# Matmul timing estimate that drives the interleaving of queued Vector and Scalar work in the two-layer graph kernel

A Trainium2 kernel in Tile, reviewed for correctness before it was run.

## The reference

~~~python
import numpy as np
import jax
import jax.numpy as jnp
def _softmax(x, axis=-1):
    return jax.nn.softmax(x, axis=axis)
def _gelu(x):
    return jax.nn.gelu(x, approximate=True)
def _silu(x):
    return jax.nn.silu(x)
def _sigmoid(x):
    return jax.nn.sigmoid(x)
def _layernorm(x, axis=-1, eps=1e-5):
    m = jnp.mean(x, axis=axis, keepdims=True)
    v = jnp.var(x, axis=axis, keepdims=True)
    return (x - m) / jnp.sqrt(v + eps)
def _scatter_add(tgt, idx, src, axis=0):
    return tgt.at[idx].add(src)
def _segment_sum(src, seg, n):
    return jax.ops.segment_sum(src, seg, n)
kernel_name = 'mk_adj_resnorm_d2_adj_512_bfedf4'
def setup_inputs(seed: int = 0):
    np.random.seed(seed)
    _w = jnp.asarray
    def _rec_inputs():
        import jax
        import jax.numpy as jnp
        _gk = jax.random.key(seed)
        x = -0.0003929 + 0.9999 * jax.random.normal(jax.random.fold_in(_gk, 1), (64, 256, 512), jnp.float32)
        _a = jax.random.bernoulli(jax.random.fold_in(_gk, 2), 0.125, (64, 256, 256))
        _a = jnp.logical_or(_a, jnp.swapaxes(_a, -1, -2))
        _a = jnp.logical_or(_a, jnp.eye(256, dtype=bool))
        _af = _a.astype(jnp.float32)
        _af = _af * jax.random.uniform(jax.random.fold_in(_gk, 3), (64, 256, 256), jnp.float32, 0.05, 1)
        adj = _af
        _nm = jnp.ones((64, 256), dtype=bool)
        nodemask = jnp.where(_nm, 1.0, 0.0).astype(jnp.float32)
        return x, adj, nodemask
    x, adj, nodemask = _rec_inputs()
    def _L0_gnn_setup():
        import jax, jax.numpy as jnp
        import numpy as np
        EPS = 1e-06
        key = jax.random.key(seed)
        k1, k2, k3 = jax.random.split(key, 3)
        B, N, F, O = (8, 4096, 512, 512)
        x = jax.random.normal(k1, (B, N, F), dtype=jnp.float32)
        adj = jax.random.uniform(k2, (B, N, N), dtype=jnp.float32)
        W = jax.random.normal(k3, (O, 2 * F), dtype=jnp.float32) * (1.0 / np.sqrt(2 * F))
        return {'x': x, 'adj': adj, 'W': W}
    _L0_gnn_all = _L0_gnn_setup()
    _L0_gnn_in = {k: v for k, v in _L0_gnn_all.items() if k in ('W', )}
    del _L0_gnn_all
    def _L1_gnn_setup():
        import jax, jax.numpy as jnp
        import numpy as np
        B, N, IN_DIM, ATT_DIM = (2, 8192, 512, 512)
        key = jax.random.key(seed)
        k1, k2, k3, k4 = jax.random.split(key, 4)
        X = jax.random.normal(k1, (B, N, IN_DIM), dtype=jnp.float32)
        adj = jax.random.uniform(k2, (B, N, N), dtype=jnp.float32)
        mask = jnp.ones((B, N), dtype=jnp.float32)
        Wqk = jax.random.normal(k3, (IN_DIM, 2 * ATT_DIM), dtype=jnp.float32) / np.sqrt(IN_DIM)
        Wv = jax.random.normal(k4, (IN_DIM, IN_DIM), dtype=jnp.float32) / np.sqrt(IN_DIM)
        return {'X': X, 'adj': adj, 'mask': mask, 'Wqk': Wqk, 'Wv': Wv}
    _L1_gnn_all = _L1_gnn_setup()
    _L1_gnn_in = {k: v for k, v in _L1_gnn_all.items() if k in ('Wqk', 'Wv', )}
    del _L1_gnn_all
    return {
        "x": x,
        "adj": adj,
        "nodemask": nodemask,
        "L0_gnn_W": _L0_gnn_in["W"],
        "L1_gnn_Wqk": _L1_gnn_in["Wqk"],
        "L1_gnn_Wv": _L1_gnn_in["Wv"],
    }
def reference(x, adj, nodemask, L0_gnn_W, L1_gnn_Wqk, L1_gnn_Wv):
    import jax
    import jax.numpy as jnp
    def _L0_gnn_ref(x, adj, W):
        import jax, jax.numpy as jnp
        import numpy as np
        EPS = 1e-06
        deg = jnp.sum(adj, axis=-1, keepdims=True)
        agg = jnp.einsum('bij,bjf->bif', adj, x) / jnp.maximum(deg, EPS)
        cat = jnp.concatenate([x, agg], axis=2)
        out = jnp.einsum('bnf,of->bno', cat, W)
        return jax.nn.relu(out)
    def _L1_gnn_ref(X, adj, mask, Wqk, Wv):
        import jax, jax.numpy as jnp
        import numpy as np
        B, N, IN_DIM, ATT_DIM = (2, 8192, 512, 512)
        qk = X @ Wqk
        q, k = jnp.split(qk, 2, axis=-1)
        v = X @ Wv
        att_dim = q.shape[-1]
        inv_scale = 1.0 / jnp.sqrt(jnp.float32(att_dim))
        k_m = k * mask[:, :, None]
        agg = jnp.einsum('bij,bjd->bid', adj, k_m)
        w = inv_scale * mask * jnp.einsum('bid,bid->bi', q, agg)
        L = jax.nn.softmax(w, axis=1)[:, :, None] * v
        return L
    x = _layernorm(x + _L0_gnn_ref(x, adj, L0_gnn_W), axis=-1)
    x = _layernorm(x + _L1_gnn_ref(x, adj, nodemask, L1_gnn_Wqk, L1_gnn_Wv), axis=-1)
    return x
~~~

## The kernel before

This version deadlocked:

~~~text
DeadlockException: Deadlock detected!
Tile adj_996 (needed by I-997, InstDMACopy from kernel.py::111) is waiting for a slot of tag 'adj' (without tag= or offset=, a tile's tag is its name) of pool 'pool' (bufs=2); all of that tag's slots are held by adj_370, adj_661.
Tile v_915 (needed by I-929, InstTensorCopy from kernel.py::42) is waiting for a slot of tag 'v' (without tag= or offset=, a tile's tag is its name) of pool 'late' (bufs=2); all of that tag's slots are held by v_582, v_583.
If the tiles on a line above must be live at the same time, raise bufs= for their tag or give some of them another tag.
  line 647, in kernel: with tile.TileContext(nc) as tc:
~~~

~~~python
from collections import deque
from contextlib import ExitStack
import concourse.bass as bass
import concourse.tile as tile
from concourse import mybir
from concourse._compat import with_exitstack
from concourse.masks import make_identity
F32 = mybir.dt.float32
BF16 = mybir.dt.bfloat16
AF = mybir.ActivationFunctionType
OP = mybir.AluOpType
AX = mybir.AxisListType
P = 128
Q = 32
DEG_EPS = 1e-6
LN_EPS = 1e-5
A11, A21, A12, A22 = ((u, v) for u in range(2) for v in range(2))
S1, S2, S3, S4 = range(4)
class Side:
    def __init__(self, pool, name):
        self.pool, self.name = pool, name
        self.a = pool.tile([P, 2, 2, 2, 2, P], F32, name=name)
        self.s = self.i = None
    def open_sums(self):
        self.s = self.pool.tile([P, 2, 4, 2, P], F32, name=self.name + "_s")
        self.i = self.pool.tile([P, 4, 3, P], F32, name=self.name + "_i")
    def block(self, s, ks):
        return self.s[:, ks, s] if isinstance(s, int) else self.a[:, ks, s[0], :, s[1]]
    def chunk(self, s, k, e):
        return self.s[:, k, s, e] if isinstance(s, int) else self.a[:, k, s[0], e, s[1]]
    def first_row(self, k, e):
        return self.a[:, k, :, e, 0]
class InOrder:
    def __init__(self, tc, engine, clock, cost):
        self.tc, self.engine, self.clock, self.cost, self.free = tc, engine, clock, cost, 0.0
    def __getattr__(self, name):
        def do(out, *args, **kwargs):
            size = 1
            for n in out.shape[1:]:
                size *= n
            self.free = max(self.free, self.clock[0]) + self.cost(name, size)
            return self.tc.keep_in_program_order(getattr(self.engine, name)(out, *args, **kwargs))
        return do
@with_exitstack
def resnorm_kernel(
    ctx: ExitStack,
    tc: tile.TileContext,
    x: bass.AP,
    x_t: bass.AP,
    adj: bass.AP,
    adj_t: bass.AP,
    mask_t: bass.AP,
    w_t: bass.AP,
    wqk_t: bass.AP,
    wv: bass.AP,
    out: bass.AP,
):
    nc = tc.nc
    B, N, F = x.shape
    A = wqk_t.shape[0] // 2
    NT, NF, NA = N // P, F // P, A // P
    H, HF = NF // 2, F // 2
    NP = B // 2
    assert NT == 2 and NF == 4 and B % 2 == 0
    inv_scale = 1.0 / float(A) ** 0.5
    nc.scalar.preload_act_table_set("natural_log_exp_and_others")
    const = ctx.enter_context(tc.tile_pool(name="const", bufs=1))
    pool = ctx.enter_context(tc.tile_pool(name="pool", bufs=1))
    small = ctx.enter_context(tc.tile_pool(name="small", bufs=4))
    psum = ctx.enter_context(tc.tile_pool(name="psum", bufs=1, space=bass.MemoryType.PSUM))
    dram = ctx.enter_context(tc.tile_pool(name="dram", bufs=2, space=bass.MemoryType.DRAM))
    banks = [[psum.tile([P, F], F32, name=f"bank{2 * n + k}") for k in range(2)] for n in range(4)]
    (adjs, rows, xs, Xs, rdegs, sumsA, sumsM, owns, ys, zs, aggs, vs, x1Ts, scores, columns, rows_d, rows_w,
     probs) = ({} for _ in range(18))
    clock, chains = [0.0], []
    vec = InOrder(tc, nc.vector, clock, lambda name, n: 0.07 + n / 960)
    act = InOrder(tc, nc.scalar, clock,
                  lambda name, n: 0.07 + n / 1200 if name == "copy" else 0.2 + n / 1000)
    gp = InOrder(tc, nc.gpsimd, clock, lambda name, n: 0.0)
    room = {vec: 0.4, act: 0.3}
    def queue(rank, name, *steps):
        chains.append((rank, name, [clock[0]], deque(steps)))
        chains.sort(key=lambda c: c[0])
    def step(chain):
        _, _, ready, steps = chain
        eng, work = steps.popleft()
        work()
        ready[0] = eng.free + 0.3 if steps and steps[0][0] is not eng else 0.0
        if not steps:
            chains.remove(chain)
    def tick():
        while True:
            for c in list(chains):
                if c[2][0] <= clock[0] and c[3][0][0].free <= clock[0] + room[c[3][0][0]]:
                    step(c)
                    break
            else:
                return
    def flush(*names):
        for c in list(chains):
            while c in chains and (not names or c[1] in names):
                step(c)
    def run(order, **units):
        for name in order.split():
            units[name].pop(0)()
    places = [None]
    def mm(ps, a, b, start=False):
        tc.keep_in_program_order(nc.tensor.matmul(ps, a, b, start=start, stop=True, skip_group_check=True))
        clock[0] += 0.43 if tuple(ps.shape[1:]) == (F,) else 0.215
    def first(out, in_):
        return tc.keep_in_program_order(nc.sync.dma_start(out, in_))
    send = first
    def load_adj(j):
        adjs[j] = pool.tile([P, 2, NT, N], F32, name="adj", bufs=2)
        for k in range(2):
            first(adjs[j][:, k], adj_t[2 * j + k].rearrange("(t p) i -> p t i", p=P))
    def load_rows(j):
        rows[j] = pool.tile([P, 2 * NT * F], F32, name="turn")[:, :2 * NT * N].rearrange(
            "p (k t n) -> p k t n", k=2, t=NT)
        for k in range(2):
            first(rows[j][:, k], adj[2 * j + k].rearrange("(t p) j -> p t j", p=P))
    def load_x(j):
        xs[j] = pool.tile([P, 2, NT, F], F32, name="x")
        for k in range(2):
            first(xs[j][:, k], x[2 * j + k].rearrange("(t p) f -> p t f", p=P))
    def load_xT(j):
        Xs[j] = Side(pool, "xT")
        for k in range(2):
            first(Xs[j].a[:, k].rearrange("p h e t n -> p (h e) (t n)"),
                   x_t[2 * j + k].rearrange("(c p) n -> p c n", p=P))
    w0 = const.tile([P, 2 * NF, F], F32, name="w0")
    w1 = const.tile([P, 2 * NF, F], F32, name="w1")
    setup = ExitStack()
    sp = setup.enter_context(tc.tile_pool(name="setup", bufs=1))
    wqk = sp.tile([P, 2 * NA, F], F32, name="wqk")
    for a in range(NA):
        src = wqk_t.rearrange("(h a p) f -> a p h f", p=P, h=2)[a]
        first(wqk.rearrange("p (h a) f -> a p h f", h=2)[a], src)
    w0_of = w_t.rearrange("(k h p) o -> k p h o", p=P, h=H)
    for k in (0, 2):
        first(w0[:, k * H:(k + 1) * H, :], w0_of[k])
    load_xT(0)
    for k in (3, 1):
        first(w0[:, k * H:(k + 1) * H, :], w0_of[k])
    load_adj(0)
    load_rows(0)
    load_x(0)
    mask_sb = const.tile([P, B, NT], F32, name="mask_sb")
    first(mask_sb, mask_t)
    first(w1[:, NF:, :], wv.rearrange("(c p) o -> p c o", p=P))
    ident = const.tile([P, P], F32, name="ident")
    make_identity(nc, ident)
    eps = const.tile([P, 1], F32, name="eps")
    vec.memset(eps, LN_EPS)
    wide = [const.tile([P, Q], F32, name=f"wide{k}") for k in (0, 1)]
    for w in wide:
        vec.memset(w, 0.0)
    ones = const.tile([1, P], BF16, name="ones")
    vec.memset(ones, 1.0)
    def fill(pair):
        for k in range(2):
            mm(pair[k].rearrange("p (a n) -> p a n", n=P), ones,
               ones[:, None, :].to_broadcast([1, F // P, P]), start=True)
    for pair in banks:
        fill(pair)
    def weight_product(c, ps):
        def unit(a):
            def go():
                mm(ps, wqk[:, a, c * P:(c + 1) * P], wqk[:, NA + a, :], start=(a == 0))
                if a == NA - 1:
                    act.copy(w1[:, c, :], ps)
                tick()
            return go
        return [unit(a) for a in range(NA)]
    def weight_sums(w, name, do):
        b11, b21, b12, b22 = (w[:, k * H:(k + 1) * H, :] for k in range(4))
        t1, t2, t4 = (const.tile([P, H, F], F32, name=f"{name}{k}") for k in (1, 2, 4))
        it = const.tile([P, 3, 3, HF], F32, name=f"{name}i")
        sides = {"B22": b22, "T2": t2, "T3": b12, "T4": t4}
        sub = lambda *args: do(lambda: vec.tensor_sub(*args))
        sub(t1, b12, b11)
        sub(t2, b22, t1)
        sub(b12, b22, b12)
        sub(t4, b21, t2)
        both = w[:, :NF, :].rearrange("p (h e) f -> p h e f", h=2)
        for b, k in ((both, slice(0, 2)), (t1[:, None], slice(2, 3))):
            c11, c12, c21, c22 = (b[:, :, e, h * HF:(h + 1) * HF] for e in range(2) for h in range(2))
            i1, i2, i4 = (it[:, r, k] for r in range(3))
            sub(i1, c12, c11)
            sub(i2, c22, i1)
            sub(c12, c22, c12)
            sub(i4, c21, i2)
        for n, (p, b) in enumerate((("P1", b11), ("P2", b21), ("P5", t1))):
            sides[p] = {"B11": b[:, 0, :HF], "B21": b[:, 1, :HF], "B22": b[:, 1, HF:], "T3": b[:, 0, HF:],
                        "T1": it[:, 0, n], "T2": it[:, 1, n], "T4": it[:, 2, n]}
        return sides
    def outer_sums(X, eng, ks=slice(0, 2)):
        if X.s is None:
            X.open_sums()
        a = lambda s: X.block(s, ks)
        return [(eng, lambda: eng.tensor_add(a(S1), a(A21), a(A22))),
                (eng, lambda: eng.tensor_sub(a(S2), a(S1), a(A11))),
                (eng, lambda: eng.tensor_sub(a(S3), a(A11), a(A21))),
                (eng, lambda: eng.tensor_sub(a(S4), a(A12), a(S2)))]
    def run_now(steps):
        for _, work in steps:
            work()
    def inner_sums(X, eng, part):
        if X.s is None:
            X.open_sums()
        ks, b = ((slice(0, 2), X.first_row), (slice(2, 3), lambda k, e: X.s[:, k, S1:S1 + 1, e]))[part]
        a11, a12, a21, a22 = (b(k, e) for k in range(2) for e in range(2))
        i = [X.i[:, r, ks] for r in range(4)]
        for to, op, c, d in ((i[0], OP.add, a21, a22), (i[1], OP.subtract, i[0], a11),
                             (i[2], OP.subtract, a11, a21), (i[3], OP.subtract, a12, i[1])):
            eng.tensor_tensor(to, c, d, op=op)
    def adj_sums(j):
        a, s = adjs[j], pool.tile([P, 4, 2, P], F32, name="sa", bufs=2)
        a11, a21, a12, a22 = (a[:, :, t, h * P:(h + 1) * P] for t in range(2) for h in range(2))
        gp.tensor_add(s[:, 0], a21, a22)
        gp.tensor_sub(s[:, 1], s[:, 0], a11)
        gp.tensor_sub(s[:, 2], a11, a21)
        gp.tensor_sub(s[:, 3], a12, s[:, 1])
        return {"A11": a11, "A12": a12, "A22": a22, "S1": s[:, 0], "S2": s[:, 1], "S3": s[:, 2], "S4": s[:, 3]}
    def mask_adj(j):
        def mask(k, t):
            act.activation(adjs[j][:, k, t], adjs[j][:, k, t], AF.Copy,
                           scale=mask_sb[:, 2 * j + k, t:t + 1])
        queue(4, "mask", *[(act, lambda k=k, t=t: mask(k, t)) for k in range(2) for t in range(NT)])
    def degrees(j):
        deg = small.tile([P, 2, NT], F32, name="deg")
        rdeg = rdegs[j] = small.tile([P, 2, NT], F32, name="rdeg")
        r = rows.pop(j)
        def degree(k, t):
            act.activation(r[:, k, t], r[:, k, t], AF.Copy, accum_out=deg[:, k, t:t + 1])
        def invert():
            vec.tensor_scalar(rdeg, deg, DEG_EPS, None, op0=OP.max)
            vec.reciprocal(rdeg, rdeg)
        queue(3, "degrees", *[(act, lambda k=k, t=t: degree(k, t)) for k in range(2) for t in range(NT)],
              (vec, invert))
    def inner(p, X, sides, w, q, done=lambda fifth: None):
        n, block = {"P1": (0, A11), "P2": (1, A12), "P5": (2, S1)}[p]
        b = sides[p]
        s = lambda r: X.i[:, r, n]
        lo, hi = w[:, :HF], w[:, HF:]
        fifth = []
        def first_two():
            mm(hi, s(0), b["T1"], start=True)
            mm(lo, X.chunk(block, 0, 0), b["B11"])
            act.copy(q[0][:, :HF], lo)
            tick()
        def second():
            mm(lo, s(1), b["T2"])
            act.copy(q[0][:, HF:], lo)
            tick()
        def third():
            mm(lo, s(2), b["T3"])
            act.copy(q[1].rearrange("p (h f) -> p h f", h=2),
                           lo[:, None, :].to_broadcast([P, 2, HF]))
            fifth.append(small.tile([P, HF], F32, name="fifth", bufs=3))
            act.copy(fifth[0], hi)
            mm(q[0][:, :HF], X.chunk(block, 0, 1), b["B21"])
            tick()
        def last_two():
            mm(q[1][:, :HF], X.chunk(block, 1, 1), b["T4"])
            mm(q[0][:, HF:], s(3), b["B22"])
            if p != "P2":
                for k in range(2):
                    vec.tensor_add(q[k][:, HF:], q[k][:, HF:], fifth[0])
            done(fifth[0])
            tick()
        return [first_two, second, third, last_two]
    def add_fifth(to, fifth):
        return vec.tensor_add(to, to, fifth[:, None, :].to_broadcast([P, 2, HF]))
    def outer(ps, k, X, slot, b, done=None):
        def unit(e):
            def go():
                mm(ps[k], X.chunk(slot, k, e), b[:, e])
                if e == H - 1 and done:
                    done(k)
                tick()
            return go
        return [unit(e) for e in range(H)]
    def sums_T(val):
        b11, b12, b21, b22 = (val[:, :, t, h * HF:(h + 1) * HF] for t in range(NT) for h in range(2))
        tv = pool.tile([P, 4, 2, HF], F32, name="tv")
        t1, t2, t3, t4 = (tv[:, r] for r in range(4))
        vec.tensor_sub(t1, b12, b11)
        vec.tensor_sub(t2, b22, t1)
        vec.tensor_sub(t3, b22, b12)
        vec.tensor_sub(t4, b21, t2)
        return {"B11": b11, "B21": b21, "B22": b22, "T1": t1, "T2": t2, "T3": t3, "T4": t4}
    def gather(a, w, dst, u, p5, p2):
        r11, r12, r21, r22 = (dst[:, :, t, h * HF:(h + 1) * HF] for t in range(NT) for h in range(2))
        def twice(ps, s, b, start=True):
            for k in range(2):
                mm(ps[:, k * HF:(k + 1) * HF], a[s][:, k], w[b][:, k], start=start and k == 0)
        def of(ps):
            return ps.rearrange("p (k f) -> p k f", k=2)
        def u1():
            twice(u, "A11", "B11")
            act.copy(r11, of(u))
            tick()
        def g2():
            twice(p2, "A12", "B21")
            vec.tensor_add(r11, of(p2), r11)
            tick()
        def g5():
            twice(p5, "S1", "T1")
            tick()
        def u2():
            twice(u, "S2", "T2", start=False)
            act.copy(r12, of(u))
            tick()
        def u3():
            twice(u, "S3", "T3", start=False)
            act.copy(r22, of(u))
            vec.tensor_add(r22, of(p5), r22)
            tick()
        def g3():
            twice(p5, "S4", "B22", start=False)
            vec.tensor_add(r12, of(p5), r12)
            tick()
        def u4():
            twice(u, "A22", "T4", start=False)
            act.copy(r21, of(u))
            tick()
        return dict(a=[u1], b=[g2], c=[g5], d=[u2], e=[u3], f=[g3], g=[u4])
    def layer_norm(src, mv, n):
        rstd, shift = (small.tile([P, n], F32, name=x) for x in ("rstd", "shift"))
        def stats(t):
            st = small.tile([P, 6], F32, name="st")
            vec.bn_stats(st, src[:, t])
            vec.bn_aggr(mv[:, t], st)
        def factor():
            act.activation(rstd, mv[:, :, 1], AF.Ln, bias=eps)
            act.activation(rstd, rstd, AF.Exp, scale=-0.5)
        def shifts():
            vec.scalar_tensor_tensor(shift, mv[:, :, 0], -1.0, rstd, op0=OP.mult, op1=OP.mult)
        def scale(t):
            act.activation(src[:, t], src[:, t], AF.Identity, bias=shift[:, t:t + 1], scale=rstd[:, t:t + 1])
        return [(vec, lambda t=t: stats(t)) for t in range(n)], [(act, factor), (vec, shifts)] + [
            (act, lambda t=t: scale(t)) for t in range(n)]
    def norm0(j):
        own, z, rdeg = owns[j], zs.pop(j), rdegs.pop(j)
        x1Ts[j] = Side(pool, "x1T")
        sq = []
        def scaled(k, t):
            o = own[:, k, t]
            vec.scalar_tensor_tensor(o, z[:, k, t], rdeg[:, k, t:t + 1], o, op0=OP.mult, op1=OP.add)
        def residual(k, t):
            o = own[:, k, t]
            vec.scalar_tensor_tensor(o, o, 0.0, xs[j][:, k, t], op0=OP.max, op1=OP.add)
        def turn(k, t):
            if not sq:
                sq.append(pool.tile([P, 2 * NT * F], F32, name="turn").rearrange(
                    "p (b k c t q) -> p b k c t q", b=P // Q, k=2, c=NF, t=NT))
            vec.transpose(sq[0][:, :, k, :, t].rearrange("p b c q -> p c b q"), own[:, k, t])
        def place(r):
            to = x1Ts[j].a.rearrange("f k h e t (a q) -> f (k h e t) a q", q=Q)
            for n in r:
                a, b = n // (P // Q), n % (P // Q)
                send(to[b * Q:(b + 1) * Q, :, a],
                     sq[0][a * Q:(a + 1) * Q, b].rearrange("p k c t q -> p (k c t) q"))
        places[0] = place
        for k in range(2):
            mv = small.tile([P, NT, 2], F32, name="mv")
            stats, scale = layer_norm(own[:, k], mv, NT)
            work = []
            for t in range(NT):
                work += [(vec, lambda k=k, t=t: scaled(k, t)), (vec, lambda k=k, t=t: residual(k, t)), stats[t]]
            turns = [(vec, lambda k=k, t=t: turn(k, t)) for t in range(NT)] if j < NP - 1 else []
            queue(1, "norm", *work, *scale, *turns)
    def scale_scores(j, to):
        vec.scalar_tensor_tensor(to, scores.pop(j), inv_scale, mask_sb[:, 2 * j:2 * j + 2, :],
                                       op0=OP.mult, op1=OP.mult)
    def send_scores(j):
        w = columns[j] = wide[j % 2]
        scale_scores(j, w[:, :2 * NT].rearrange("p (k t) -> p k t", k=2))
        turned = small.tile([P, Q], F32, name="turned", bufs=2)
        vec.transpose(turned, w)
        d = rows_d[j] = dram.tile([P, Q], F32, name="d")
        send(d, turned)
    def fetch_scores(j):
        row = rows_w[j] = small.tile([P, P // Q, 2 * NT * Q], F32, name="row", bufs=1)
        d = rows_d.pop(j).rearrange("(a c) q -> a c q", c=Q)[:, :2 * NT, :]
        send(row, d.rearrange("a c q -> a (c q)").partition_broadcast(P))
    def softmax(j):
        w, row = columns.pop(j), rows_w.pop(j)
        top, total = (small.tile([P, 2], F32, name=x) for x in ("top", "total"))
        rk = row.rearrange("p a (k c) -> p k a c", k=2)
        p = probs[j] = small.tile([P, 2, NT], F32, name="probs", bufs=2)
        def exp(k):
            act.activation(rk[:, k], rk[:, k], AF.Exp, bias=top[:, k:k + 1], accum_out=total[:, k:k + 1])
            act.activation(p[:, k], w[:, k * NT:(k + 1) * NT], AF.Exp, bias=top[:, k:k + 1])
        def divide():
            vec.reciprocal(total, total)
            vec.tensor_tensor(p, p, total[:, :, None].to_broadcast([P, 2, NT]), op=OP.mult)
            finish(j)
        queue(0, "softmax", (vec, lambda: vec.reduce_max(top, rk, axis=AX.XY, negate=True)),
              (act, lambda: exp(0)), (act, lambda: exp(1)), (vec, divide))
    def finish(j):
        v, x1 = vs[j], owns.pop(j)
        def add(k, t):
            vec.scalar_tensor_tensor(v[k][:, t], v[k][:, t], probs[j][:, k, t:t + 1], x1[:, k, t],
                                     op0=OP.mult, op1=OP.add)
        def last(k, scale):
            scale()
            first(out[2 * j + k].rearrange("(t p) f -> p t f", p=P), v[k])
        for k in range(2):
            mv = small.tile([P, NT, 2], F32, name="mv")
            stats, scale = layer_norm(v[k], mv, NT)
            work = []
            for t in range(NT):
                work += [(vec, lambda k=k, t=t: add(k, t)), stats[t]]
            queue(2, "finish", *work, *scale[:-1], (act, lambda k=k, scale=scale: last(k, scale[-1][1])))
    def turn_last(X, x1, k, ps):
        for t in range(NT):
            for c in range(NF):
                tc.keep_in_program_order(
                    nc.tensor.transpose(ps[t][:, c * P:(c + 1) * P], x1[:, k, t, c * P:(c + 1) * P], ident))
            copy = act.copy if t else vec.tensor_copy
            copy(X.a[:, k, :, :, t].rearrange("p h e m -> p (h e) m"), ps[t].rearrange("p (c m) -> p c m", c=NF))
    def softmax_last(j, k, w, ps):
        wr = ps[0][:1, :N]
        for t in range(NT):
            tc.keep_in_program_order(nc.tensor.transpose(wr[:, t * P:(t + 1) * P], w[:, k, t:t + 1], ident))
        top = small.tile([1, 1], F32, name="top1", bufs=2)
        vec.reduce_max(top, wr, axis=AX.X, negate=True)
        e = small.tile([P, HF], F32, name="fifth", bufs=3)[:1]
        total = small.tile([1, 1], F32, name="total1", bufs=2)
        act.activation(e, wr, AF.Exp, bias=top, accum_out=total)
        vec.reciprocal(total, total)
        vec.tensor_scalar(e, e, total, None, op0=OP.mult)
        for t in range(NT):
            tc.keep_in_program_order(
                nc.tensor.transpose(ps[1][:, t:t + 1], e[:, t * P:(t + 1) * P], ident[:1, :1]))
        vec.tensor_copy(probs[j][:, k], ps[1][:, :NT])
    def layer0(j, o, u, y):
        own, yt = owns[j], ys[j]
        def after_p1(fifth):
            for k in range(2):
                act.copy(own[:, k, 0], u[k])
        def after_p2(fifth):
            for k in range(2):
                vec.tensor_add(own[:, k, 0], o[k], own[:, k, 0])
            add_fifth(own[:, :, 0, HF:], fifth)
        def after_p6(k):
            act.copy(yt[:, k, 0], u[k])
        def after_p7(k):
            act.copy(yt[:, k, 1], u[k])
            vec.tensor_add(yt[:, k, 1], y[k], yt[:, k, 1])
        def after_p4(k):
            act.copy(own[:, k, 1], u[k])
        def after_p3(k):
            vec.tensor_add(yt[:, k, 0], y[k], yt[:, k, 0])
        def after_p5(fifth):
            pass
        return after_p1, after_p2, after_p3, after_p4, after_p5, after_p6, after_p7
    def layer1(j, q, o, u, y):
        agg = aggs[j]
        sc = scores[j] = small.tile([P, 2, NT], F32, name="scores", bufs=3)
        def dot(a, k, t):
            vec.scalar_tensor_tensor(a, a, 1.0, agg[:, k, t], op0=OP.mult, op1=OP.mult,
                                           accum_out=sc[:, k, t:t + 1])
        def after_p1(fifth):
            for k in range(2):
                act.copy(q[:, k], u[k])
        def after_p2(fifth):
            for k in range(2):
                vec.tensor_add(q[:, k], o[k], q[:, k])
            add_fifth(q[:, :, HF:], fifth)
        def after_p6(k):
            act.copy(vs[j][k][:, 0], u[k])
        def after_p7(k):
            act.copy(vs[j][k][:, 1], u[k])
        def after_p5(fifth):
            for k in range(2):
                vec.tensor_add(vs[j][k][:, 1], y[k], vs[j][k][:, 1])
        def after_agg():
            for k in range(2):
                dot(q[:, k], k, 0)
        def after_p4(k):
            dot(u[k], k, 1)
        def after_p3(k):
            vec.tensor_add(vs[j][k][:, 0], y[k], vs[j][k][:, 0])
        return after_p1, after_p2, after_p3, after_p4, after_p5, after_p6, after_p7, after_agg
    def pairs(ps, X, slot, b, done):
        return outer(ps, 0, X, slot, b, done) + outer(ps, 1, X, slot, b, done)
    wp = banks[2]
    run("m m m m n n n n", m=weight_product(0, wp[0]), n=weight_product(1, wp[1]))
    W0 = weight_sums(w0, "t0_", lambda work: work())
    run_now(outer_sums(Xs[0], vec))
    inner_sums(Xs[0], gp, 0)
    inner_sums(Xs[0], gp, 1)
    sumsA[0] = adj_sums(0)
    degrees(0)
    W1 = None
    pu, py, pf, pw = banks
    open1 = None
    late = None
    for j in range(NP):
        if j == 1:
            setup.close()
            late = ctx.enter_context(tc.tile_pool(name="late", bufs=1))
            W1 = weight_sums(w1, "t1_", lambda work: queue(9, "w1", (vec, work)))
        X = Xs.pop(j)
        owns[j] = pool.tile([P, 2, NT, F], F32, name="own", bufs=3)
        if j > 0:
            load_adj(j)
            sumsA[j] = adj_sums(j)
        u, y, o = pf, py, pu
        ys[j] = pool.tile([P, 2, NT, F], F32, name="y")
        a1, a2, a3, a4, a5, a6, a7 = layer0(j, o, u, y)
        i = inner("P1", X, W0, pw[0], u, a1)
        k = inner("P5", X, W0, pw[1], y, a5)
        m = inner("P2", X, W0, pw[0], o, a2)
        p, q = pairs(u, X, S2, W0["T2"], a6), pairs(u, X, S3, W0["T3"], a7)
        r, s = pairs(y, X, S4, W0["B22"], a3), pairs(u, X, A22, W0["T4"], a4)
        if j == 0:
            f = weight_product(2, pu[0]) + weight_product(3, pu[1])
            run("i f k f i f k f i f k i f k f f", i=i, k=k, f=f)
        elif j == 1:
            run("i k i k i k i k", i=i, k=k)
            flush("norm")
            places[0](range(16))
        else:
            run("f i f k", i=i, k=k, f=open1)
            flush("norm")
            places[0](range(2))
            send_scores(j - 2)
            places[0](range(2, 5))
            fetch_scores(j - 2)
            places[0](range(5, 16))
            run("i f k f i f k i f k", i=i, k=k, f=open1)
        if j > 0:
            flush("mask")
            sumsM[j - 1] = adj_sums(j - 1)
            load_x(j)
            if j + 1 < NP:
                load_rows(j + 1)
        run("m p p m", m=m, p=p)
        if j > 1:
            softmax(j - 2)
        run("p p m q q q q m", m=m, p=p, q=q)
        if j > 0:
            Y = x1Ts.pop(j - 1)
            inner_sums(Y, gp, 0)
            queue(1, "sums", *outer_sums(Y, vec), (vec, lambda: inner_sums(Y, gp, 1)))
        run("r r r r", r=r)
        T = sums_T(ys[j])
        if 0 < j < NP - 1:
            degrees(j + 1)
        zs[j] = pool.tile([P, 2, NT, F], F32, name="z")
        g = gather(sumsA.pop(j), T, zs[j], pw[1], y[1], y[0])
        if j == 0:
            run("s s a b s c d s e g f", s=s, **g)
        else:
            u2, o2, y2 = o, pf, y
            aggs[j - 1] = late.tile([P, 2, NT, F], F32, name="agg")
            b1, b2, b3, b4, b5, b6, b7, b8 = layer1(j - 1, ys[j][:, :, 0], o2, u2, y2)
            jj = inner("P1", Y, W1, pw[0], u2, b1)
            k = inner("P2", Y, W1, y[0], o2, b2)
            run("s s j a b s j c d s j e k j g k f", s=s, j=jj, k=k, **g)
        if j + 1 < NP:
            load_xT(j + 1)
            if j == 0:
                load_rows(1)
                degrees(1)
            run_now(outer_sums(Xs[j + 1], gp))
            inner_sums(Xs[j + 1], gp, 0)
            inner_sums(Xs[j + 1], gp, 1)
        flush("finish", "sums", "degrees", "w1")
        if j > 0:
            vs[j - 1] = [late.tile([P, NT, F], F32, name="v", bufs=2) for _ in range(2)]
            T = sums_T(owns[j - 1])
            g = gather(sumsM.pop(j - 1), T, aggs[j - 1], pw[0], o2[1], o2[0])
            h, q = pairs(u2, Y, S2, W1["T2"], b6), pairs(u2, Y, S3, W1["T3"], b7)
            n = inner("P5", Y, W1, pw[1], y2, b5)
            open1 = pairs(u2, Y, A22, W1["T4"], b4) + pairs(y2, Y, S4, W1["B22"], b3)
            run("k h h n k", k=k, h=h, n=n)
            norm0(j)
            mask_adj(j)
            run("h h a n b q d q n c q e q p n g p f", h=h, n=n, q=q, p=open1, **g)
            b8()
            py, pu = pu, py
        else:
            norm0(0)
            mask_adj(0)
            flush("norm")
    j = NP - 1
    X = x1Ts[j]
    run("f f f f f f", f=open1)
    send_scores(j - 1)
    fetch_scores(j - 1)
    flush()
    sumsM[j] = adj_sums(j)
    T = sums_T(owns[j])
    for k in range(2):
        turn_last(X, owns[j], k, (pf, pw)[k])
        run_now(outer_sums(X, vec, slice(k, k + 1)))
    inner_sums(X, gp, 0)
    inner_sums(X, gp, 1)
    softmax(j - 1)
    for pair in (pf, pw):
        fill(pair)
    u, o, y = pf, pu, py
    aggs[j] = late.tile([P, 2, NT, F], F32, name="agg")
    q = pool.tile([P, 2, NT, F], F32, name="y")[:, :, 0]
    b1, b2, b3, b4, b5, b6, b7, b8 = layer1(j, q, o, u, y)
    g = gather(sumsM.pop(j), T, aggs[j], pw[0], o[1], o[0])
    run("i a i b i c i d e f g", i=inner("P1", X, W1, pw[1], u, b1), **g)
    flush()
    vs[j] = [late.tile([P, NT, F], F32, name="v", bufs=2) for _ in range(2)]
    h, q = pairs(u, X, S2, W1["T2"], b6), pairs(u, X, S3, W1["T3"], b7)
    run("m h i h m h i h m q i q m q q i", m=inner("P2", X, W1, pw[1], o, b2), h=h, q=q,
        i=inner("P5", X, W1, pw[0], y, b5))
    b8()
    run("h h h h", h=pairs(u, X, A22, W1["T4"], b4))
    w = small.tile([P, 2, NT], F32, name="w", bufs=1)
    scale_scores(j, w)
    run("h h h h", h=pairs(y, X, S4, W1["B22"], b3))
    probs[j] = small.tile([P, 2, NT], F32, name="probs", bufs=2)
    for k in range(2):
        softmax_last(j, k, w, (pw, pu)[k])
    finish(j)
    flush()
def kernel(x, adj, nodemask, L0_gnn_W, L1_gnn_Wqk, L1_gnn_Wv):
    import numpy as np
    import concourse.bacc as bacc
    from concourse.bass_utils import run_bass_kernel_spmd
    B, N, F = x.shape
    nc = bacc.Bacc("TRN2", target_bir_lowering=False, num_devices=1, dynamic_dma_scratch_size=1024)
    given = {
        "x": np.ascontiguousarray(x),
        "x_t": np.ascontiguousarray(np.transpose(x, (0, 2, 1))),
        "adj": np.ascontiguousarray(adj),
        "adj_t": np.ascontiguousarray(np.transpose(adj, (0, 2, 1))),
        "mask_t": np.ascontiguousarray(np.transpose(np.reshape(nodemask, (B, N // P, P)), (2, 0, 1))),
        "w_t": np.ascontiguousarray(np.transpose(L0_gnn_W)),
        "wqk_t": np.ascontiguousarray(np.transpose(L1_gnn_Wqk)),
        "wv": np.ascontiguousarray(L1_gnn_Wv),
    }
    args = [nc.dram_tensor(n, a.shape, mybir.dt.from_np(a.dtype), kind="ExternalInput").ap()
            for n, a in given.items()]
    args.append(nc.dram_tensor("out", (B, N, F), F32, kind="ExternalOutput").ap())
    with tile.TileContext(nc) as tc:
        resnorm_kernel(tc, *args)
    r = run_bass_kernel_spmd(nc, [given], core_ids=[0])
    return r.results[0]["out"]
~~~

## The change

The kernel emits its matmuls in a fixed order and slots deferred Vector and Scalar steps (norms, softmax, output, weight sums) between them, using an estimated tensor-engine clock. The change doubles the cost charged per matmul, to 0.86 for a 512-wide output and 0.43 otherwise, and recognises a full-width output by its last dimension. With more estimated time per matmul, queued chains should be emitted earlier, so that `softmax` and then `finish` run before the `v` slots are needed again.

~~~diff
--- before.py
+++ after.py
@@ -105,9 +105,9 @@
             units[name].pop(0)()
     places = [None]
     def mm(ps, a, b, start=False):
         tc.keep_in_program_order(nc.tensor.matmul(ps, a, b, start=start, stop=True, skip_group_check=True))
-        clock[0] += 0.43 if tuple(ps.shape[1:]) == (F,) else 0.215
+        clock[0] += 0.86 if ps.shape[-1] == F else 0.43
     def first(out, in_):
         return tc.keep_in_program_order(nc.sync.dma_start(out, in_))
     send = first
     def load_adj(j):
~~~

## The check

The check is the build for the chip, then a run in the instruction-level simulator with its race detector on. The run must end, and the outputs must be finite and agree with the reference within bounds. The ways it can end:

A. it passes
B. a data race: two accesses to the same memory (SBUF, PSUM or DRAM) that nothing orders, a PSUM bank conflict among them
C. a semaphore race: a wait that different increments can meet, or an increment or clear that is not ordered with a wait and can change what the wait sees
D. deadlock or hang: instructions wait on each other for ever, whether the build finds the cycle, the simulator stops, or the run times out
E. NaN or inf turns up in an output or on the way
F. wrong values: finite, but they differ from the reference by more than the check allows
G. a read of memory that was never written or still holds another tile's data, or an access out of bounds
H. the build refuses the kernel: no space, an operand or instruction that the hardware rules do not allow, or a check of the builder such as low-precision accumulation
I. the chip stops the program with an error

## The review, before the run

**What the change can move.** `clock[0]` feeds only `tick()`, `InOrder.free` and chain readiness. The matmul order is unchanged; only the place of queued steps in program order moves. The new width test classifies every `mm` as before (banks 512; halves, gather and `fill` smaller), so all costs simply double.

**Slots of `v`, inside the loop.** `late.tile([P, NT, F], F32, name="v", bufs=2)` is called twice per trip, so one pair fills the tag. The old pair is released by the output DMA in `finish`, which `divide`, the last step of `softmax`, queues. `flush("finish", "sums", "degrees", "w1")` does not name softmax, so `divide` must have been ticked before it.
- From `softmax(j - 2)` to that flush the clock now advances 6.88 + 3.44 + 13.76 = 24.1, against 12.0 before.
- Vector is nearly idle when softmax is queued. `reduce_max` goes at the first `p`, the two `exp` steps among the `q` units, and `divide` at the third `r`.
- 18 units remain, so the reported trip-2 deadlock is cured.

**Slots of `v`, after the loop (least trusted).** `flush()` walks `list(chains)`, a snapshot. A `finish` queued by a `divide` that runs inside that flush is left behind. `divide` for pair 30 must therefore be ticked within `run("i a i b i c i d e f g")`.
- Before that run, Vector is charged `sums_T` (2.4), two `turn_last` copies (1.2) and eight 256-wide `outer_sums` (2.7). Transposes do not advance the clock, and `fill` adds only 1.72 without a tick.
- Taking the clock as 48.6 there, `vec.free` is about 54.0. With `g2` and the P1 adds it reaches 55.2, so `reduce_max` first fits at `d` (clock 55.04, room 0.4).
- At `e`, the 0.497 Scalar copy exceeds the 0.3 room. `exp(0)` goes at `f`. At `g` another 0.497 copy blocks `exp(1)`.
- `flush()` then runs `exp(1)` and `divide`. Both `finish(30)` chains are queued but not in the snapshot.

The next run starts `m h i h`. The second `h` calls `after_p6`, which emits `act.copy(vs[j][k][:, 0], u[k])`, the first write of a pair-31 `v`. Only three ticks precede it, enough for some adds and statistics of `finish(30)`. Its factor, both scales and the DMA come later. Scalar is held to program order, so the copy waits for a slot whose release needs later Scalar instructions. This is the same cycle as the earlier report, moved to the tail, and the build finds it. A slightly earlier `reduce_max` does not help, because Scalar is busy at `i`, `d`, `e` and `g`.

**Second doubt: `W1` in trip 1.** Its sums are rank-9 queued steps flushed only after `run("s s j a b ...")`, yet `j` reads `W1["P1"]["T1"]`. Flushing norm at the end of trip 0 leaves Vector about 8.7 ahead. By the first `j`, only the four outer sums are emitted, so the matmul would read unwritten `t1_i`. That would give NaN in simulation. The old timing has the same order, and its build got past that point to the deadlock, so this would show only after a successful build.

**Checked and found safe.**
- `own` (3), `agg`, `z`, `y`, `x`, `tv`: last reads precede the next first write in each loop trip.
- `turn`: `degrees` is flushed before the norm transposes, and `place` runs before the next `load_rows`.
- `adj` and `sa`: both gathers of a trip precede the next load; the old `adj_996` wait followed from the stall.
- `x1T`: the A22 units of `open1` finish before `place`.
- `fifth`: at most two live of three.
- `mv`, `rstd`, `shift`: at most four live of four.
- PSUM bits: `fill` and full-bank writes leave them set, as the Trainium skill's PSUM page requires for adding onto Scalar-written data.
- Both Strassen-Winograd levels give the right blocks.
- SBUF: about 227.4 KB of 228.3 KB per partition.

Chances: A 3%, B 1%, C 1%, D 86%, E 4%, F 1%, G 3%, H 1%, I 0%.
Forecast: D

## The result

The version deadlocked.

~~~text
DeadlockException: Deadlock detected!
Tile v_12010 (needed by I-12029, InstTensorCopy from kernel.py::42) is waiting for a slot of tag 'v' (without tag= or offset=, a tile's tag is its name) of pool 'late' (bufs=2); all of that tag's slots are held by v_11774, v_11775.
If the tiles on a line above must be live at the same time, raise bufs= for their tag or give some of them another tag.
  line 647, in kernel: with tile.TileContext(nc) as tc:
~~~

## The repair

A later version passed the same check. Against the failing version:

~~~diff
--- before.py
+++ after.py
@@ -97,9 +97,11 @@
             else:
                 return
     def flush(*names):
-        for c in list(chains):
-            while c in chains and (not names or c[1] in names):
-                step(c)
+        while True:
+            c = next((c for c in chains if not names or c[1] in names), None)
+            if not c:
+                return
+            step(c)
     def run(order, **units):
         for name in order.split():
             units[name].pop(0)()
@@ -549,6 +551,7 @@
             queue(1, "sums", *outer_sums(Y, vec), (vec, lambda: inner_sums(Y, gp, 1)))
         run("r r r r", r=r)
         T = sums_T(ys[j])
+        flush("w1")
         if 0 < j < NP - 1:
             degrees(j + 1)
         zs[j] = pool.tile([P, 2, NT, F], F32, name="z")
@@ -570,7 +573,7 @@
             run_now(outer_sums(Xs[j + 1], gp))
             inner_sums(Xs[j + 1], gp, 0)
             inner_sums(Xs[j + 1], gp, 1)
-        flush("finish", "sums", "degrees", "w1")
+        flush("softmax", "finish", "sums", "degrees")
         if j > 0:
             vs[j - 1] = [late.tile([P, NT, F], F32, name="v", bufs=2) for _ in range(2)]
             T = sums_T(owns[j - 1])
~~~

## Which parts matter

Each of these was run through the same check:

- only the part of the repair at lines 100 to 102 (from `for c in list(chains):`) of the failing version: read memory that it had not written, or went out of bounds ("RuntimeError: Attempt to read data for sbuf tensor t1_i_368 (id: 56) accessed memory that's uninitialized")
- only the part of the repair at lines 552 to 552 (from `if 0 < j < NP - 1:`) of the failing version: deadlocked, as before
- only the part of the repair at lines 573 to 573 (from `flush("finish", "sums", "degrees", "w1")`) of the failing version: deadlocked, as before
- the repair without its part at lines 100 to 102 (from `for c in list(chains):`) of the failing version: deadlocked, as before
- the repair without its part at lines 552 to 552 (from `if 0 < j < NP - 1:`) of the failing version: read memory that it had not written, or went out of bounds ("RuntimeError: Attempt to read data for sbuf tensor t1_i_368 (id: 56) accessed memory that's uninitialized")
- the repair without its part at lines 573 to 573 (from `flush("finish", "sums", "degrees", "w1")`) of the failing version: passed the check

## Why

**Where the wait is.** `flush` begins with `for c in list(chains):`, a snapshot. A chain queued by a step that runs inside `flush` is not visited. Only one step queues another chain: `divide`, last in the softmax chain, calls `finish(j)`.

Inside the loop every flush names its chains and none names softmax, so old and new `flush` behave alike there. They can differ only at the nameless `flush()` calls, all of which stand after the loop. The run with only lines 100 to 102 repaired no longer deadlocks, so the deadlock lies after the loop. B is 64 and NP is 32, and the only `v` tiles created after the loop are the pair `vs[31]`. The pair before it, `vs[30]`, fills both slots (`bufs=2`). The waiter is therefore a `vs[31]` tile and the holders, `v_11774` and `v_11775`, are `vs[30]`.

**Code order.**
1. `vs[30]` is created and first written in trip 31.
2. After the loop, `softmax(j - 1)` queues the softmax of pair 30.
3. The `flush()` after `run("i a i b i c i d e f g", ...)` runs the rest of that chain. `divide` queues both finish chains too late for the snapshot.
4. `vs[31]` is created. In `run("m h i h ...")` the second `h` calls `after_p6`, which emits `act.copy(vs[j][k][:, 0], u[k])`. This is the first write of `vs[31][0]` and the printed InstTensorCopy from line 42.
5. The `last` steps of both `finish(30)` chains, each a final scaling and the output DMA, come after that copy, since both `vs[30]` slots are still held at it.

**The cycle.** `InOrder` keeps Scalar in program order, so the later scaling activations wait behind the copy. The copy waits for a slot. The slot is freed only after the output DMA, and the DMA waits for the scaling.

The changed line doubles `clock[0]` and so moves the queued steps. With it, the loop trips build. Nothing in it makes `flush` follow newly queued chains.

**The repair.**
- *Lines 100 to 102.* The new `flush` searches `chains` again after every step until none matches. `finish(30)` is then emitted whole, output DMA included, before the copy. The order itself is corrected and `bufs` stays at 2, so this is a cure. Without this part the kernel deadlocks as before. Alone, it exposes a second fault: the read of uninitialised `t1_i_368`.
- *`flush("w1")` at line 552.* This cures the second fault. The `W1` sums are queued at rank 9 in trip 1 and were flushed only after `run("s s j a b s j ...")`. In that run, `inner` reads parts of `t1_i` such as `b["T1"]`. A matmul traced before the write has no write to wait for. Without this part the `t1_i` error returns. Alone, it leaves the deadlock.
- *Line 573.* Naming softmax is not needed: the repair passes without it, and alone it deadlocks. With the new `flush` it makes the loop independent of whether `divide` was ticked in time.

**Not settled.** No run shows how many steps of softmax 30 were left at that `flush()`, or how much of `finish(30)` was ticked before the copy. The runs do not say which read of `t1_i` raised the error, nor whether the earlier timing would have met either fault.

## On a chip

The build refused the kernel with `DeadlockException`, so nothing reached a chip. If that order were forced onto one, Scalar would be expected to stall for good at the copy: the Trainium skill's TensorE page says ScalarE's queue is strict FIFO, and its page on debugging hangs lists unsatisfiable dependencies as a cause. This was not run.

## The review in hindsight

The review was right in letter and mechanism. The deciding step was: "A `finish` queued by a `divide` that runs inside that flush is left behind." It joined the snapshot in `flush`, the `finish(j)` call inside `divide`, and the Scalar copy that first writes pair 31. The run with only lines 100 to 102 repaired agrees.

Its clock figures, such as 48.6, 54.0 and 55.04, and its placing of single softmax steps remain estimates. No run confirms them beyond `divide` not being emitted before that flush.

The second doubt was also a real fault: `W1` sums emitted after their reader, named down to `t1_i`. It correctly said this would show only after a successful build. One flaw is the predicted symptom: "That would give NaN in simulation". The simulator instead stopped at the uninitialised read, which is case G rather than E. The statement that the old timing has the same order there was not run.

## What to carry to other kernels

When a flush empties a work queue, check whether any step can queue more work, and whether the loop walks a snapshot or the live list. Where deferred steps are placed by an estimated clock, check that every slot release and every produced operand is emitted before its reuse or its reader whatever the estimate, for example by an explicit flush, because a change of the estimate moves the steps and guarantees no order. A deadlock found at build can hide a second ordering fault, so check the other deferred chains for readers emitted before their writers.
